# A change to a kernel

A Trainium2 kernel in raw Bass. Each change is traced through the code before it is run; then its result is given, and at the end why.

## The inputs

From the reference program:

~~~python
kernel_name = 'mk_adj_preln_d1_adj_r2_10f0ae'
_drawn_inputs = setup_inputs
def setup_inputs(seed: int=0):
    np.random.seed(seed)
    _w = jnp.asarray
    def _rec_inputs():
        import jax
        import jax.numpy as jnp
        _gk = jax.random.key(seed)
        x = -0.0001538 + 1 * jax.random.normal(jax.random.fold_in(_gk, 1), (128, 128, 384), jnp.float32)
        _w = (1.0 + jnp.arange(128, dtype=jnp.float32)) ** (-0.5)
        _w = _w / _w.mean()
        _pij = jnp.clip(0.125 * _w[:, None] * _w[None, :], 0.0, 1.0)
        _a = jax.random.uniform(jax.random.fold_in(_gk, 2), (128, 128, 128)) < _pij
        _a = jnp.logical_or(_a, jnp.swapaxes(_a, -1, -2))
        _a = jnp.logical_or(_a, jnp.eye(128, dtype=bool))
        _af = _a.astype(jnp.float32)
        _af = _af * jax.random.uniform(jax.random.fold_in(_gk, 3), (128, 128, 128), jnp.float32, 0.05, 4.42607)
        adj = _af
        return (x, adj)
    x, adj = _rec_inputs()
    def _L0_gnn_setup():
        import jax, jax.numpy as jnp
        import numpy as np
        NUM_HEADS = 12
        HIDDEN = 384
        HEAD = HIDDEN // NUM_HEADS
        SCALE = HIDDEN ** (-0.5)
        key = jax.random.key(seed)
        ks = jax.random.split(key, 8)
        B, N = (16, 256)
        std = HIDDEN ** (-0.5)
        return {'x': jax.random.normal(ks[0], (B, N, HIDDEN), dtype=jnp.float32), 'encoding_bias': jax.random.normal(ks[1], (B, N, N), dtype=jnp.float32), 'Wq': jax.random.normal(ks[2], (HIDDEN, HIDDEN), dtype=jnp.float32) * std, 'Wk': jax.random.normal(ks[3], (HIDDEN, HIDDEN), dtype=jnp.float32) * std, 'Wv': jax.random.normal(ks[4], (HIDDEN, HIDDEN), dtype=jnp.float32) * std, 'bv': jax.random.normal(ks[5], (HIDDEN,), dtype=jnp.float32) * 0.01, 'Wo': jax.random.normal(ks[6], (HIDDEN, HIDDEN), dtype=jnp.float32) * std, 'bo': jax.random.normal(ks[7], (HIDDEN,), dtype=jnp.float32) * 0.01}
    _L0_gnn_all = _L0_gnn_setup()
    _L0_gnn_in = {k: v for k, v in _L0_gnn_all.items() if k in ('Wq', 'Wk', 'Wv', 'bv', 'Wo', 'bo')}
    del _L0_gnn_all
    return {'x': x, 'adj': adj, 'L0_gnn_Wq': _L0_gnn_in['Wq'], 'L0_gnn_Wk': _L0_gnn_in['Wk'], 'L0_gnn_Wv': _L0_gnn_in['Wv'], 'L0_gnn_bv': _L0_gnn_in['bv'], 'L0_gnn_Wo': _L0_gnn_in['Wo'], 'L0_gnn_bo': _L0_gnn_in['bo']}
def setup_inputs(seed=0):
    import zlib
    import numpy as np
    out = dict(_drawn_inputs(seed))
    spreads = {}
    factors = {'L0_gnn_Wq': 3.928, 'L0_gnn_Wk': 3.898, 'L0_gnn_bv': 5.599, 'L0_gnn_bo': 6.18}
    for name, (base, spread) in spreads.items():
        noise = np.random.default_rng([zlib.crc32(name.encode()), seed]).standard_normal(out[name].shape)
        drawn = base * np.exp(spread * noise) if base else spread * noise
        out[name] = jnp.asarray(drawn.astype(out[name].dtype))
    for name, factor in factors.items():
        out[name] = (out[name] * factor).astype(out[name].dtype)
    return out
~~~

## The kernel

This version passes the check below.

~~~python
from contextlib import ExitStack
import concourse.bass as bass
from concourse import mybir
F32 = mybir.dt.float32
F32R = mybir.dt.float32r
ALU = mybir.AluOpType
ACT = mybir.ActivationFunctionType
AX_X = mybir.AxisListType.X
HEADS = 12
PAIR = 2
RING = 4
X_RING = 12
V_RING = 8
ASIDE_RING = 3
EPS = 1e-5
DMA = 16
SQUARE = 32
BANKS = 4
USES = ["av", "h_t", "qk0", "o", "qk1", "qk2", "v"]
AHEAD = {"av": -4, "h_t": 4, "o": -4, "v": 2}
EXP_ORDER = [t * 4 + j for half in (0, 2) for t in range(3) for j in (half, half + 1)]
def turn(step, name):
    return step * len(USES) + USES.index(name)
def first_of(step):
    return step - step % PAIR
def attention_layer(nc, x, adj, wq_t, wk_t, wv_t, wo_t, bv, bo, out):
    graphs, nodes, width = x.shape
    head = width // HEADS
    tiles = width // 128
    quads = 128 // head
    scale = float(width) ** -0.5
    squares = nodes // SQUARE
    qk_tiles = 2 * tiles
    halves = 2
    def there(graph):
        return 0 <= graph < graphs
    def landed(graph, ring):
        return DMA * (graph // ring + 1)
    def wait(eng, semaphore, value):
        if value > 0:
            eng.wait_ge(semaphore, value)
    with ExitStack() as ctx:
        def sb(name, shape, dtype=F32):
            return ctx.enter_context(nc.sbuf_tensor(name, [128, *shape], dtype))
        def sem(name):
            return ctx.enter_context(nc.semaphore(name))
        identity = sb("identity", [128])
        minus_half = sb("minus_half", [1])
        minus_one = sb("minus_one", [1])
        eps_column = sb("eps_column", [1])
        bv_rows = sb("bv_rows", [width])
        bo_rows = sb("bo_rows", [width])
        w_names = ["q", "k", "v", "o"]
        w_full = {n: sb(f"w_{n}", [tiles, width]) for n in w_names}
        w_hi = {n: sb(f"w_{n}_hi", [tiles, width], F32R) for n in w_names}
        w_lo = {n: sb(f"w_{n}_lo", [tiles, width], F32R) for n in w_names}
        x_in = sb("x_in", [X_RING, width])
        x_bo = sb("x_bo", [RING, width])
        adj_in = sb("adj_in", [RING, nodes])
        out_rows = sb("out_rows", [RING, width])
        bn_parts = sb("bn_parts", [RING, 6])
        mean_var = sb("mean_var", [RING, 2])
        var_eps = sb("var_eps", [RING, 1])
        minus_mean = sb("minus_mean", [RING, 1])
        rstd = sb("rstd", [RING, 1])
        h_rows = sb("h_rows", [2, width])
        h_hi = sb("h_hi", [2, tiles, PAIR, nodes], F32R)
        h_lo = sb("h_lo", [2, tiles, PAIR, nodes], F32R)
        qk_t = sb("qk_t", [2, qk_tiles, PAIR, nodes])
        v_rows = sb("v_rows", [V_RING, width])
        scores = sb("scores", [2, tiles, quads, nodes])
        minus_max = sb("minus_max", [2, tiles, quads])
        max_abs = sb("max_abs", [2, HEADS])
        probs = sb("probs", [2, HEADS, nodes])
        sums = sb("sums", [2, HEADS])
        inverse = sb("inverse", [2, HEADS])
        factor = sb("factor", [2, HEADS])
        turned = sb("turned", [2, squares, HEADS, SQUARE])
        attn_t = sb("attn_t", [2, squares, HEADS, SQUARE])
        o_hi = sb("o_hi", [2, tiles, nodes], F32R)
        o_lo = sb("o_lo", [2, tiles, nodes], F32R)
        aside = [nc.dram_tensor(f"aside{n}", [128, HEADS * nodes], F32, kind="Internal").ap()
                 for n in range(ASIDE_RING)]
        ps_scores = [ctx.enter_context(nc.psum_tensor(f"ps_scores{j}", [128, 512], F32))
                     for j in range(quads)]
        ps_turn = [ctx.enter_context(nc.psum_tensor(f"ps_turn{n}", [128, 512], F32))
                   for n in range(BANKS)]
        s_weights = {n: sem(f"s_weights_{n}") for n in w_names}
        s_bo = sem("s_bo")
        s_bv = sem("s_bv")
        s_x = [sem(f"s_x{s}") for s in range(X_RING)]
        s_adj = [sem(f"s_adj{s}") for s in range(RING)]
        s_stored = [sem(f"s_stored{s}") for s in range(RING)]
        s_aside = [sem(f"s_aside{s}") for s in range(ASIDE_RING)]
        s_moved = [sem(f"s_moved{s}") for s in range(2)]
        s_blank = sem("s_blank")
        s_constants = sem("s_constants")
        s_small = sem("s_small")
        s_h = sem("s_h")
        s_x_bo = sem("s_x_bo")
        s_attn = sem("s_attn")
        s_h_t = sem("s_h_t")
        s_qk = sem("s_qk")
        s_v = sem("s_v")
        s_scores = sem("s_scores")
        s_av = sem("s_av")
        s_o = sem("s_o")
        s_w_hi = sem("s_w_hi")
        s_h_hi = sem("s_h_hi")
        s_qk_out = sem("s_qk_out")
        s_exp = sem("s_exp")
        s_v_raw = sem("s_v_raw")
        s_o_hi = sem("s_o_hi")
        s_w_lo = sem("s_w_lo")
        s_parts = sem("s_parts")
        s_stats = sem("s_stats")
        s_h_lo = sem("s_h_lo")
        s_v_out = sem("s_v_out")
        s_biased = sem("s_biased")
        s_abs = sem("s_abs")
        s_inverse = sem("s_inverse")
        s_factor = sem("s_factor")
        s_turned = sem("s_turned")
        s_o_lo = sem("s_o_lo")
        s_out = sem("s_out")
        block = ctx.enter_context(nc.Block())
        def rows(dram, graph):
            return dram[bass.ds(graph, 1), :, :].rearrange("g n d -> n (g d)")
        def in_bank(step, name):
            return ps_turn[turn(step, name) % BANKS]
        def by_tile(bank):
            return bank[:, 0:width].rearrange("p (t n) -> p t n", t=tiles)
        @block.sync
        def _(sp):
            def load_x(graph):
                wait(sp, s_x_bo, graph - X_RING + 1)
                place = graph % X_RING
                sp.dma_start(x_in[:, place, :], rows(x, graph)).then_inc(s_x[place], DMA)
            def load_adj(graph):
                wait(sp, s_biased, quads * (graph - RING + 1))
                place = graph % RING
                sp.dma_start(adj_in[:, place, :], rows(adj, graph)).then_inc(s_adj[place], DMA)
            def store(graph):
                place = graph % RING
                sp.wait_ge(s_out, graph + 1)
                sp.dma_start(rows(out, graph), out_rows[:, place, :]).then_inc(s_stored[place], DMA)
            def put_aside(graph):
                place = graph % ASIDE_RING
                sp.wait_ge(s_turned, graph + 1)
                if there(graph - ASIDE_RING):
                    sp.wait_ge(s_moved[(graph - ASIDE_RING) % 2], landed(graph - ASIDE_RING, 2))
                places = aside[place].rearrange("(j a) (i f) -> i a j f", j=squares, i=squares)
                for i in range(squares):
                    sp.dma_start(places[i], turned[i * SQUARE:(i + 1) * SQUARE, graph % 2, :, :, :].rearrange(
                        "a j h n -> a j (h n)")).then_inc(s_aside[place], DMA)
            def step(s):
                if there(s + 3):
                    load_adj(s + 3)
                if there(s - 4):
                    store(s - 4)
                if there(s + 10):
                    load_x(s + 10)
                if there(s - 1):
                    put_aside(s - 1)
            def load_weights(n, w):
                sp.dma_start(w_full[n][:], w.rearrange("(t p) n -> p t n", p=128)).then_inc(s_weights[n], DMA)
            load_x(0)
            load_x(1)
            load_x(2)
            load_weights("q", wq_t)
            load_weights("k", wk_t)
            load_x(3)
            load_weights("v", wv_t)
            sp.dma_start(bv_rows[:], bv.partition_broadcast(128)).then_inc(s_bv, DMA)
            load_x(4)
            load_adj(0)
            load_x(5)
            load_adj(1)
            sp.dma_start(bo_rows[:], bo.partition_broadcast(128)).then_inc(s_bo, DMA)
            load_weights("o", wo_t)
            load_adj(2)
            for graph in range(6, 10):
                load_x(graph)
            for s in range(graphs + 4):
                step(s)
            for place in range(RING):
                sp.wait_ge(s_stored[place], DMA * (graphs // RING))
        @block.gpsimd
        def _(pool):
            def scale_of_h(graph):
                place = graph % RING
                pool.wait_ge(s_stats, graph + 1)
                nc.gpsimd.tensor_tensor(var_eps[:, place, :], mean_var[:, place, 1:2], eps_column[:],
                                        ALU.add).then_inc(s_small, 1)
                nc.gpsimd.tensor_tensor(minus_mean[:, place, :], mean_var[:, place, 0:1], minus_one[:],
                                        ALU.mult).then_inc(s_small, 1)
            def root_of_h(graph):
                place = graph % RING
                pool.wait_ge(s_small, 3 * graph + 2)
                nc.gpsimd.tensor_tensor(rstd[:, place, :], var_eps[:, place, :], minus_half[:],
                                        ALU.pow).then_inc(s_small, 1)
            def make_h(graph):
                pool.wait_ge(s_small, 3 * graph + 3)
                wait(pool, s_h_t, graph - 1)
                nc.gpsimd.tensor_scalar(h_rows[:, graph % 2, :], x_in[:, graph % X_RING, :],
                                        minus_mean[:, graph % RING, :], rstd[:, graph % RING, :],
                                        ALU.add, ALU.mult).then_inc(s_h, 1)
            def add_bo(graph):
                if graph == 0:
                    pool.wait_ge(s_bo, DMA)
                wait(pool, s_out, graph - RING + 1)
                nc.gpsimd.tensor_tensor(x_bo[:, graph % RING, :], x_in[:, graph % X_RING, :], bo_rows[:],
                                        ALU.add).then_inc(s_x_bo, 1)
            def normalise(graph):
                pool.wait_ge(s_factor, graph + 1)
                b = graph % 2
                for t in range(tiles):
                    of = slice(t * quads, (t + 1) * quads)
                    nc.gpsimd.tensor_tensor(
                        probs[:, b, of, :], probs[:, b, of, :],
                        factor[:, b, of].unsqueeze(2).to_broadcast([128, quads, nodes]),
                        ALU.mult).then_inc(s_attn, 1)
            def bias_v(graph):
                if graph == 0:
                    pool.wait_ge(s_bv, DMA)
                pool.wait_ge(s_v_raw, graph + 1)
                nc.gpsimd.tensor_tensor(v_rows[:, graph % V_RING, :], v_rows[:, graph % V_RING, :],
                                        bv_rows[:], ALU.add).then_inc(s_v_out, 1)
            def step(s):
                if there(s - 1):
                    normalise(s - 1)
                if there(s + 6):
                    scale_of_h(s + 6)
                if there(s + 5):
                    make_h(s + 5)
                if there(s + 6):
                    root_of_h(s + 6)
                if there(s - 2):
                    add_bo(s - 2)
                if there(s + 1):
                    bias_v(s + 1)
            nc.gpsimd.memset(identity[:], 0.0).then_inc(s_blank, 1)
            nc.gpsimd.memset(minus_half[:], -0.5).then_inc(s_constants, 1)
            nc.gpsimd.memset(minus_one[:], -1.0).then_inc(s_constants, 1)
            nc.gpsimd.memset(eps_column[:], EPS).then_inc(s_constants, 1)
            pool.wait_ge(s_blank, 1)
            nc.gpsimd.affine_select(out=identity[:], in_=identity[:], compare_op=ALU.not_equal,
                                    fill=1.0, base=0, pattern=[[-1, 128]],
                                    channel_multiplier=1).then_inc(s_constants, 1)
            pool.wait_ge(s_constants, 4)
            for s in range(-6, graphs + 2):
                step(s)
        @block.tensor
        def _(pe):
            def made(step, name):
                if name in AHEAD:
                    return there(step + AHEAD[name])
                return there(first_of(step) + PAIR)
            def bank(s, name):
                before = turn(s, name) - BANKS
                while before >= turn(-4, USES[0]):
                    step, n = before // len(USES), USES[before % len(USES)]
                    if made(step, n):
                        if n == "av":
                            pe.wait_ge(s_o_lo, step + AHEAD[n] + 1)
                        elif n == "o":
                            pe.wait_ge(s_out, step + AHEAD[n] + 1)
                        elif n == "h_t":
                            pe.wait_ge(s_h_lo, step + AHEAD[n] + 1)
                        elif n == "v":
                            pe.wait_ge(s_v_raw, step + AHEAD[n] + 1)
                        else:
                            pe.wait_ge(s_qk_out, tiles * (step + PAIR) + int(n[-1]) + 1)
                        break
                    before -= BANKS
                return in_bank(s, name)
            def split_product(ps, left, right):
                parts = [(0, 0), (0, 1), (1, 0)]
                for t in range(tiles):
                    for n, (a, b) in enumerate(parts):
                        last = nc.tensor.matmul(ps, left(a, t), right(b, t), start=(t == 0 and n == 0),
                                                stop=(t == tiles - 1 and n == len(parts) - 1))
                return last
            def wait_for_weight(graph, n):
                if graph == 0:
                    pe.wait_ge(s_w_lo, w_names.index(n) + 1)
            def transpose_h(s):
                graph = s + AHEAD["h_t"]
                ps = bank(s, "h_t")
                pe.wait_ge(s_h, graph + 1)
                for t in range(tiles):
                    last = nc.tensor.transpose(ps[:, t * nodes:(t + 1) * nodes],
                                               h_rows[:, graph % 2, t * 128:(t + 1) * 128], identity[:])
                last.then_inc(s_h_t, 1)
            def project_qk(s, n):
                first = first_of(s) + PAIR
                tile = s % PAIR * tiles + n
                buffer = first // PAIR % 2
                ps = bank(s, f"qk{n}")
                pe.wait_ge(s_h_lo, first + PAIR)
                name, c = w_names[tile // tiles], tile % tiles
                wait_for_weight(first, name)
                split_product(ps[:, 0:PAIR * nodes],
                              lambda a, t: (w_hi, w_lo)[a][name][:, t, c * 128:(c + 1) * 128],
                              lambda b, t: (h_hi, h_lo)[b][:, buffer, t, :, :]).then_inc(s_qk, 1)
            def project_v(s):
                graph = s + AHEAD["v"]
                buffer = graph // PAIR % 2
                ps = bank(s, "v")
                pe.wait_ge(s_h_lo, graph + 1)
                wait_for_weight(graph, "v")
                split_product(ps[:, 0:width],
                              lambda a, t: (h_hi, h_lo)[a][:, buffer, t, graph % PAIR, :],
                              lambda b, t: (w_hi, w_lo)[b]["v"][:, t, :]).then_inc(s_v, 1)
            def make_scores(graph):
                buffer = graph // PAIR % 2
                pe.wait_ge(s_qk_out, tiles * (first_of(graph) + PAIR))
                for t in range(tiles):
                    for j in range(quads):
                        if t == 0:
                            wait(pe, s_biased, quads * (graph - 1) + j + 1)
                        of = slice(j * head, (j + 1) * head)
                        last = nc.tensor.matmul(ps_scores[j][:, t * nodes:(t + 1) * nodes],
                                                qk_t[of, buffer, t, graph % PAIR, :],
                                                qk_t[of, buffer, tiles + t, graph % PAIR, :],
                                                start=True, stop=True)
                        if t == tiles - 1:
                            last.then_inc(s_scores, 1)
            def attend(s):
                graph = s + AHEAD["av"]
                ps = bank(s, "av")
                pe.wait_ge(s_moved[graph % 2], landed(graph, 2))
                pe.wait_ge(s_v_out, graph + 1)
                for t in range(tiles):
                    for j in range(quads):
                        c = (t * quads + j) * head
                        last = nc.tensor.matmul(ps[j * head:(j + 1) * head, t * nodes:(t + 1) * nodes],
                                                v_rows[:, graph % V_RING, c:c + head],
                                                attn_t[:, graph % 2, :, t * quads + j, :],
                                                start=True, stop=True)
                last.then_inc(s_av, 1)
            def project_out(s):
                graph = s + AHEAD["o"]
                ps = bank(s, "o")
                pe.wait_ge(s_o_lo, graph + 1)
                wait_for_weight(graph, "o")
                split_product(ps[:, 0:width],
                              lambda a, t: (o_hi, o_lo)[a][:, graph % 2, t, :],
                              lambda b, t: (w_hi, w_lo)[b]["o"][:, t, :]).then_inc(s_o, 1)
            def step(s):
                pair_ahead = there(first_of(s) + PAIR)
                if there(s - 4):
                    attend(s)
                if there(s):
                    make_scores(s)
                if there(s + 4):
                    transpose_h(s)
                if pair_ahead:
                    project_qk(s, 0)
                if there(s - 4):
                    project_out(s)
                if pair_ahead:
                    project_qk(s, 1)
                    project_qk(s, 2)
                if there(s + 2):
                    project_v(s)
            pe.wait_ge(s_constants, 4)
            for s in range(-4, graphs + 4):
                step(s)
        @block.scalar
        def _(act):
            def round_weight(n):
                act.wait_ge(s_weights[n], DMA)
                nc.scalar.activation(w_hi[n][:], w_full[n][:], ACT.Copy,
                                     scale=scale if n == "q" else 1.0).then_inc(s_w_hi, 1)
            def round_h(s):
                graph = s + AHEAD["h_t"]
                first = first_of(graph)
                act.wait_ge(s_h_t, graph + 1)
                wait(act, s_qk, tiles * (first - PAIR))
                wait(act, s_v, first - PAIR)
                nc.scalar.activation(h_hi[:, graph // PAIR % 2, :, graph % PAIR, :],
                                     by_tile(in_bank(s, "h_t")), ACT.Relu).then_inc(s_h_hi, 1)
            def copy_qk(s, n):
                first = first_of(s) + PAIR
                tile = s % PAIR * tiles + n
                act.wait_ge(s_qk, tiles * first + tile + 1)
                wait(act, s_scores, quads * (first - PAIR))
                nc.scalar.activation(qk_t[:, first // PAIR % 2, tile, :, :],
                                     in_bank(s, f"qk{n}")[:, 0:PAIR * nodes].rearrange(
                                         "p (g n) -> p g n", g=PAIR),
                                     ACT.Copy).then_inc(s_qk_out, 1)
            def copy_v(s):
                graph = s - 1 + AHEAD["v"]
                act.wait_ge(s_v, graph + 1)
                wait(act, s_av, graph - V_RING + 1)
                nc.scalar.activation(v_rows[:, graph % V_RING, :], in_bank(s - 1, "v")[:, 0:width],
                                     ACT.Copy).then_inc(s_v_raw, 1)
            def exponentials(graph, places):
                b = graph % 2
                for place in places:
                    h = EXP_ORDER[place]
                    if place == 0:
                        wait(act, s_turned, graph - 1)
                    if place % (HEADS // halves) == 0:
                        act.wait_ge(s_biased, quads * graph
                                    + quads // halves * (place // (HEADS // halves) + 1))
                    last = nc.scalar.activation(probs[:, b, h, :], scores[:, b, h // quads, h % quads, :],
                                                ACT.Exp, scale=-1.0,
                                                bias=minus_max[:, b, h // quads, h % quads:h % quads + 1],
                                                accum_out=sums[:, b, h:h + 1])
                    if place == HEADS - 1:
                        last.then_inc(s_exp, 1)
            def fetch(graph):
                b = graph % 2
                place = graph % ASIDE_RING
                act.wait_ge(s_aside[place], squares * landed(graph, ASIDE_RING))
                wait(act, s_av, graph - 1)
                act.dma_start(attn_t[:, b, :, :, :].rearrange("p i h n -> p (i h n)"),
                             aside[place]).then_inc(s_moved[b], DMA)
            def round_o(s):
                graph = s + AHEAD["av"]
                act.wait_ge(s_av, graph + 1)
                wait(act, s_o, graph - 1)
                nc.scalar.activation(o_hi[:, graph % 2, :, :], by_tile(in_bank(s, "av")),
                                     ACT.Copy).then_inc(s_o_hi, 1)
            def step(s):
                pair_ahead = there(first_of(s) + PAIR)
                if there(s - 1):
                    exponentials(s - 1, (11,))
                if there(s - 3):
                    fetch(s - 3)
                if there(s - 4):
                    round_o(s)
                if there(s + 1):
                    copy_v(s)
                if there(s + 4):
                    round_h(s)
                if there(s):
                    exponentials(s, (0,))
                if pair_ahead:
                    copy_qk(s, 0)
                if there(s):
                    exponentials(s, range(1, 7))
                if pair_ahead:
                    copy_qk(s, 1)
                if there(s):
                    exponentials(s, (7, 8))
                if pair_ahead:
                    copy_qk(s, 2)
                if there(s):
                    exponentials(s, (9, 10))
            for s in range(-4, graphs + 4):
                if s < -1:
                    round_weight("qkv"[s + 4])
                step(s)
                if s == 0:
                    round_weight("o")
        @block.vector
        def _(dve):
            def rest_of_weight(n):
                dve.wait_ge(s_w_hi, w_names.index(n) + 1)
                if n == "q":
                    nc.vector.scalar_tensor_tensor(out=w_lo[n][:], in0=w_full[n][:], scalar=scale,
                                                   in1=w_hi[n][:].bitcast(F32), op0=ALU.mult,
                                                   op1=ALU.subtract).then_inc(s_w_lo, 1)
                else:
                    nc.vector.tensor_tensor(w_lo[n][:], w_full[n][:], w_hi[n][:].bitcast(F32),
                                            ALU.subtract).then_inc(s_w_lo, 1)
            def statistics(graph):
                place = graph % X_RING
                dve.wait_ge(s_x[place], landed(graph, X_RING))
                nc.vector.bn_stats(bn_parts[:, graph % RING, :], x_in[:, place, :]).then_inc(s_parts, 1)
            def mean(graph):
                place = graph % RING
                dve.wait_ge(s_parts, graph + 1)
                wait(dve, s_h, graph - RING + 1)
                nc.vector.bn_aggr(mean_var[:, place, :], bn_parts[:, place, :]).then_inc(s_stats, 1)
            def rest_of_h(s):
                graph = s + AHEAD["h_t"]
                of = (slice(None), graph // PAIR % 2, slice(None), graph % PAIR, slice(None))
                dve.wait_ge(s_h_hi, graph + 1)
                nc.vector.scalar_tensor_tensor(
                    out=h_lo[of], in0=by_tile(in_bank(s, "h_t")), scalar=0.0,
                    in1=h_hi[of].bitcast(F32), op0=ALU.max, op1=ALU.subtract).then_inc(s_h_lo, 1)
            def bias_scores(graph, j):
                place = graph % RING
                if j == 0:
                    dve.wait_ge(s_adj[place], landed(graph, RING))
                    wait(dve, s_exp, graph - 1)
                dve.wait_ge(s_scores, quads * graph + j + 1)
                for t in range(tiles):
                    last = nc.vector.tensor_tensor_reduce(
                        out=scores[:, graph % 2, t, j, :], in0=ps_scores[j][:, t * nodes:(t + 1) * nodes],
                        in1=adj_in[:, place, :], scale=-1.0, scalar=3.0e38, op0=ALU.add, op1=ALU.min,
                        accum_out=minus_max[:, graph % 2, t, j:j + 1])
                last.then_inc(s_biased, 1)
            def zero_rows(graph):
                of = scores[:, graph % 2, :, :, :].rearrange("p t j m -> p (t j) m")
                dve.wait_ge(s_biased, quads * (graph + 1))
                nc.vector.tensor_reduce(max_abs[:, graph % 2, :], of, AX_X, ALU.max,
                                        apply_absolute_value=True).then_inc(s_abs, 1)
            def turn_squares(graph):
                b = graph % 2
                dve.wait_ge(s_attn, tiles * (graph + 1))
                if there(graph - 2):
                    dve.wait_ge(s_aside[(graph - 2) % ASIDE_RING], squares * landed(graph - 2, ASIDE_RING))
                nc.vector.transpose(turned[:, b, :, :, :].rearrange("p j h n -> p h j n"),
                                    probs[:, b, :, :].rearrange("p h (j n) -> p h j n", j=squares)
                                    ).then_inc(s_turned, 1)
            def invert(graph):
                b = graph % 2
                dve.wait_ge(s_exp, graph + 1)
                nc.vector.reciprocal(inverse[:, b, :], sums[:, b, :]).then_inc(s_inverse, 1)
            def factors(graph):
                b = graph % 2
                dve.wait_ge(s_inverse, graph + 1)
                dve.wait_ge(s_abs, graph + 1)
                wait(dve, s_attn, tiles * (graph - 1))
                nc.vector.scalar_tensor_tensor(out=factor[:, b, :], in0=max_abs[:, b, :], scalar=0.0,
                                               in1=inverse[:, b, :], op0=ALU.is_gt,
                                               op1=ALU.mult).then_inc(s_factor, 1)
            def rest_of_o(s):
                graph = s + AHEAD["av"]
                dve.wait_ge(s_o_hi, graph + 1)
                nc.vector.tensor_tensor(o_lo[:, graph % 2, :, :], by_tile(in_bank(s, "av")),
                                        o_hi[:, graph % 2, :, :].bitcast(F32),
                                        ALU.subtract).then_inc(s_o_lo, 1)
            def make_out(s):
                graph = s + AHEAD["o"]
                place = graph % RING
                dve.wait_ge(s_o, graph + 1)
                dve.wait_ge(s_x_bo, graph + 1)
                wait(dve, s_stored[place], DMA * (graph // RING))
                nc.vector.tensor_tensor(out_rows[:, place, :], in_bank(s, "o")[:, 0:width],
                                        x_bo[:, place, :], ALU.add).then_inc(s_out, 1)
            def step(s):
                if there(s - 1):
                    invert(s - 1)
                if there(s + 7):
                    statistics(s + 7)
                if there(s - 1):
                    factors(s - 1)
                if there(s + 7):
                    mean(s + 7)
                if there(s - 4):
                    rest_of_o(s)
                if there(s):
                    for j in range(quads):
                        bias_scores(s, j)
                if there(s + 4):
                    rest_of_h(s)
                if there(s - 1):
                    turn_squares(s - 1)
                if there(s - 4):
                    make_out(s)
                if there(s):
                    zero_rows(s)
            def first_statistics(graph):
                statistics(graph)
                mean(graph)
            for graph in range(3):
                first_statistics(graph)
            rest_of_weight("q")
            rest_of_h(-4)
            first_statistics(3)
            first_statistics(4)
            rest_of_weight("k")
            rest_of_h(-3)
            first_statistics(5)
            rest_of_weight("v")
            rest_of_h(-2)
            for s in range(-1, graphs + 4):
                step(s)
                if s == 0:
                    rest_of_weight("o")
_INS = ["x", "adj", "L0_gnn_Wq", "L0_gnn_Wk", "L0_gnn_Wv", "L0_gnn_Wo", "L0_gnn_bv", "L0_gnn_bo"]
def kernel(**inputs):
    import numpy as np
    import concourse.bacc as bacc
    from concourse.bass_utils import run_bass_kernel_spmd
    nc = bacc.Bacc("TRN2", target_bir_lowering=False, num_devices=1)
    arrays, args = {}, []
    for name in _INS:
        a = np.asarray(inputs[name])
        if "_W" in name:
            a = a.T
        a = np.ascontiguousarray(a)
        arrays[f"in_{name}"] = a
        args.append(nc.dram_tensor(f"in_{name}", a.shape, mybir.dt.from_np(a.dtype), kind="ExternalInput").ap())
    shape = inputs["x"].shape
    args.append(nc.dram_tensor("out_rows_dram", shape, F32, kind="ExternalOutput").ap())
    attention_layer(nc, *args)
    r = run_bass_kernel_spmd(nc, [arrays], core_ids=[0])
    return r.results[0]["out_rows_dram"]
~~~

## The check

Each version is built for the chip and then run in the instruction-level simulator with its race detector on. The run must end, and the outputs must be finite and agree with the reference within bounds. A version can fail by a data race, a semaphore race, a deadlock, NaN or inf, wrong values, a read of memory that it has not written, or a refusal by the build. The simulator fills memory that was never written with NaN and refuses most reads of bytes that still belong to an earlier tile.

## Change 1, to the kernel above

~~~diff
--- before.py
+++ after.py
@@ -18,6 +18,8 @@
 BANKS = 4
 USES = ["av", "h_t", "qk0", "o", "qk1", "qk2", "v"]
 AHEAD = {"av": -4, "h_t": 4, "o": -4, "v": 2}
+BY_PE = 2
+LAST_TILES = (0, 2, 1)
 EXP_ORDER = [t * 4 + j for half in (0, 2) for t in range(3) for j in (half, half + 1)]
 def turn(step, name):
     return step * len(USES) + USES.index(name)
@@ -93,6 +95,7 @@
         s_stored = [sem(f"s_stored{s}") for s in range(RING)]
         s_aside = [sem(f"s_aside{s}") for s in range(ASIDE_RING)]
         s_moved = [sem(f"s_moved{s}") for s in range(2)]
+        s_fetched_last = sem("s_fetched_last")
         s_blank = sem("s_blank")
         s_constants = sem("s_constants")
         s_small = sem("s_small")
@@ -123,11 +126,22 @@
         s_turned = sem("s_turned")
         s_o_lo = sem("s_o_lo")
         s_out = sem("s_out")
+        s_last_scaled = sem("s_last_scaled")
+        s_last_t = sem("s_last_t")
+        s_last_dve = sem("s_last_dve")
+        s_last_act = sem("s_last_act")
         block = ctx.enter_context(nc.Block())
         def rows(dram, graph):
             return dram[bass.ds(graph, 1), :, :].rearrange("g n d -> n (g d)")
         def in_bank(step, name):
-            return ps_turn[turn(step, name) % BANKS]
+            if step < graphs:
+                return ps_turn[turn(step, name) % BANKS]
+            begin = turn(graphs - 1, "av") + 1
+            return ps_turn[(begin - step % 2 if name == "av" else begin + 1 + step % 2) % BANKS]
+        def squares_of(bank):
+            return bank[:].rearrange("p (h i a) -> p i h a", h=quads, i=squares)
+        def attn_tile(graph, t):
+            return attn_t[:, graph % 2, :, t * quads:(t + 1) * quads, :]
         def by_tile(bank):
             return bank[:, 0:width].rearrange("p (t n) -> p t n", t=tiles)
         @block.sync
@@ -162,6 +176,12 @@
                     load_x(s + 10)
                 if there(s - 1):
                     put_aside(s - 1)
+            def fetch_last(graph):
+                place = graph % ASIDE_RING
+                sp.wait_ge(s_aside[place], squares * landed(graph, ASIDE_RING))
+                sp.wait_ge(s_av, graph - 1)
+                sp.dma_start(attn_t[:, graph % 2, :, :, :].rearrange("p i h n -> p (i h n)"),
+                             aside[place]).then_inc(s_fetched_last, DMA)
             def load_weights(n, w):
                 sp.dma_start(w_full[n][:], w.rearrange("(t p) n -> p t n", p=128)).then_inc(s_weights[n], DMA)
             load_x(0)
@@ -181,8 +201,13 @@
             load_adj(2)
             for graph in range(6, 10):
                 load_x(graph)
-            for s in range(graphs + 4):
+            for s in range(graphs - BY_PE):
                 step(s)
+            put_aside(graphs - BY_PE - 1)
+            store(graphs - BY_PE - 4)
+            fetch_last(graphs - BY_PE - 1)
+            for graph in range(graphs - BY_PE - 3, graphs):
+                store(graph)
             for place in range(RING):
                 sp.wait_ge(s_stored[place], DMA * (graphs // RING))
         @block.gpsimd
@@ -220,6 +245,13 @@
                         probs[:, b, of, :], probs[:, b, of, :],
                         factor[:, b, of].unsqueeze(2).to_broadcast([128, quads, nodes]),
                         ALU.mult).then_inc(s_attn, 1)
+            def normalise_last(graph, t):
+                pool.wait_ge(s_factor, graph + 1)
+                of = slice(t * quads, (t + 1) * quads)
+                nc.gpsimd.tensor_tensor(
+                    probs[:, graph % 2, of, :], probs[:, graph % 2, of, :],
+                    factor[:, graph % 2, of].unsqueeze(2).to_broadcast([128, quads, nodes]),
+                    ALU.mult).then_inc(s_attn, 1)
             def bias_v(graph):
                 if graph == 0:
                     pool.wait_ge(s_bv, DMA)
@@ -248,8 +280,11 @@
                                     fill=1.0, base=0, pattern=[[-1, 128]],
                                     channel_multiplier=1).then_inc(s_constants, 1)
             pool.wait_ge(s_constants, 4)
-            for s in range(-6, graphs + 2):
+            for s in range(-6, graphs):
                 step(s)
+            add_bo(graphs - 2)
+            add_bo(graphs - 1)
+            normalise_last(graphs - 1, LAST_TILES[-1])
         @block.tensor
         def _(pe):
             def made(step, name):
@@ -257,6 +292,15 @@
                     return there(step + AHEAD[name])
                 return there(first_of(step) + PAIR)
             def bank(s, name):
+                if s >= graphs:
+                    if s - 2 >= graphs:
+                        if name == "av":
+                            pe.wait_ge(s_o_lo, s - 2 + AHEAD[name] + 1)
+                        else:
+                            pe.wait_ge(s_out, s - 2 + AHEAD[name] + 1)
+                    elif name == "o":
+                        pe.wait_ge(s_out, graphs - 4)
+                    return in_bank(s, name)
                 before = turn(s, name) - BANKS
                 while before >= turn(-4, USES[0]):
                     step, n = before // len(USES), USES[before % len(USES)]
@@ -326,19 +370,65 @@
                                                 start=True, stop=True)
                         if t == tiles - 1:
                             last.then_inc(s_scores, 1)
+            def attend_tile(graph, ps, t):
+                for j in range(quads):
+                    c = (t * quads + j) * head
+                    last = nc.tensor.matmul(ps[j * head:(j + 1) * head, t * nodes:(t + 1) * nodes],
+                                            v_rows[:, graph % V_RING, c:c + head],
+                                            attn_t[:, graph % 2, :, t * quads + j, :],
+                                            start=True, stop=True)
+                return last
             def attend(s):
                 graph = s + AHEAD["av"]
                 ps = bank(s, "av")
-                pe.wait_ge(s_moved[graph % 2], landed(graph, 2))
+                if graph < graphs - BY_PE - 1:
+                    pe.wait_ge(s_moved[graph % 2], landed(graph, 2))
+                elif graph < graphs - BY_PE:
+                    pe.wait_ge(s_fetched_last, DMA)
+                else:
+                    pe.wait_ge(s_last_dve, tiles)
                 pe.wait_ge(s_v_out, graph + 1)
                 for t in range(tiles):
-                    for j in range(quads):
-                        c = (t * quads + j) * head
-                        last = nc.tensor.matmul(ps[j * head:(j + 1) * head, t * nodes:(t + 1) * nodes],
-                                                v_rows[:, graph % V_RING, c:c + head],
-                                                attn_t[:, graph % 2, :, t * quads + j, :],
-                                                start=True, stop=True)
+                    last = attend_tile(graph, ps, t)
                 last.then_inc(s_av, 1)
+            def turn_tile(graph, t, ps):
+                for j in range(quads):
+                    last = nc.tensor.transpose(ps[:, j * nodes:(j + 1) * nodes],
+                                               probs[:, graph % 2, t * quads + j, :], identity[:])
+                last.then_inc(s_last_t, 1)
+            def turn_attn(graph):
+                pe.wait_ge(s_biased, quads * graphs)
+                for t in range(tiles):
+                    pe.wait_ge(s_attn, tiles * graph + t + 1)
+                    turn_tile(graph, t, ps_scores[t])
+            def turn_last(graph):
+                for n, t in enumerate(LAST_TILES):
+                    if t == LAST_TILES[-1]:
+                        pe.wait_ge(s_attn, tiles * graph + 1)
+                    else:
+                        pe.wait_ge(s_last_scaled, n + 1)
+                    wait(pe, s_last_dve, n)
+                    turn_tile(graph, t, ps_scores[(n + tiles) % quads])
+            def attend_last(s):
+                graph = s + AHEAD["av"]
+                ps = bank(s, "av")
+                pe.wait_ge(s_v_out, graph + 1)
+                for n, t in enumerate(LAST_TILES):
+                    if n % 2:
+                        pe.wait_ge(s_last_dve, tiles + 1)
+                    else:
+                        pe.wait_ge(s_last_act, n // 2 + 1)
+                    attend_tile(graph, ps, t).then_inc(s_av, 1)
+            def project_last(s):
+                graph = s + AHEAD["o"]
+                ps = bank(s, "o")
+                for n, t in enumerate(LAST_TILES):
+                    pe.wait_ge(s_o_lo, graph + n + 1)
+                    for m, (a, b) in enumerate([(0, 0), (0, 1), (1, 0)]):
+                        last = nc.tensor.matmul(ps[:, 0:width], (o_hi, o_lo)[a][:, graph % 2, t, :],
+                                                (w_hi, w_lo)[b]["o"][:, t, :], start=(n == 0 and m == 0),
+                                                stop=(n == tiles - 1 and m == 2))
+                last.then_inc(s_o, 1)
             def project_out(s):
                 graph = s + AHEAD["o"]
                 ps = bank(s, "o")
@@ -365,8 +455,18 @@
                 if there(s + 2):
                     project_v(s)
             pe.wait_ge(s_constants, 4)
-            for s in range(-4, graphs + 4):
+            for s in range(-4, graphs):
                 step(s)
+            attend(graphs)
+            turn_attn(graphs - 2)
+            project_out(graphs)
+            attend(graphs + 1)
+            project_out(graphs + 1)
+            attend(graphs + 2)
+            turn_last(graphs - 1)
+            project_out(graphs + 2)
+            attend_last(graphs + 3)
+            project_last(graphs + 3)
         @block.scalar
         def _(act):
             def round_weight(n):
@@ -424,6 +524,21 @@
                 wait(act, s_o, graph - 1)
                 nc.scalar.activation(o_hi[:, graph % 2, :, :], by_tile(in_bank(s, "av")),
                                      ACT.Copy).then_inc(s_o_hi, 1)
+            def copy_last(graph, n):
+                t = LAST_TILES[n]
+                act.wait_ge(s_last_t, tiles + n + 1)
+                act.wait_ge(s_av, graph - 1)
+                nc.scalar.activation(attn_tile(graph, t), squares_of(ps_scores[(n + tiles) % quads]),
+                                     ACT.Copy).then_inc(s_last_act, 1)
+            def round_last(s):
+                graph = s + AHEAD["av"]
+                for n, t in enumerate(LAST_TILES):
+                    act.wait_ge(s_av, graph + n + 1)
+                    if n == 0:
+                        wait(act, s_o, graph - 1)
+                    nc.scalar.activation(o_hi[:, graph % 2, t, :],
+                                         in_bank(s, "av")[:, t * nodes:(t + 1) * nodes],
+                                         ACT.Copy).then_inc(s_o_hi, 1)
             def step(s):
                 pair_ahead = there(first_of(s) + PAIR)
                 if there(s - 1):
@@ -450,12 +565,23 @@
                     copy_qk(s, 2)
                 if there(s):
                     exponentials(s, (9, 10))
-            for s in range(-4, graphs + 4):
+            for s in range(-4, graphs - 1):
                 if s < -1:
                     round_weight("qkv"[s + 4])
                 step(s)
                 if s == 0:
                     round_weight("o")
+            exponentials(graphs - 2, (11,))
+            fetch(graphs - 4)
+            round_o(graphs - 1)
+            exponentials(graphs - 1, range(0, 6))
+            round_o(graphs)
+            exponentials(graphs - 1, range(6, 12))
+            round_o(graphs + 1)
+            copy_last(graphs - 1, 0)
+            copy_last(graphs - 1, 2)
+            round_o(graphs + 2)
+            round_last(graphs + 3)
         @block.vector
         def _(dve):
             def rest_of_weight(n):
@@ -534,6 +660,31 @@
                 wait(dve, s_stored[place], DMA * (graph // RING))
                 nc.vector.tensor_tensor(out_rows[:, place, :], in_bank(s, "o")[:, 0:width],
                                         x_bo[:, place, :], ALU.add).then_inc(s_out, 1)
+            def copy_attn(graph):
+                dve.wait_ge(s_av, graph - 1)
+                for t in range(tiles):
+                    dve.wait_ge(s_last_t, t + 1)
+                    nc.vector.tensor_copy(attn_tile(graph, t), squares_of(ps_scores[t])).then_inc(s_last_dve, 1)
+            def normalise_last(graph, t):
+                dve.wait_ge(s_factor, graph + 1)
+                of = slice(t * quads, (t + 1) * quads)
+                nc.vector.tensor_tensor(
+                    probs[:, graph % 2, of, :], probs[:, graph % 2, of, :],
+                    factor[:, graph % 2, of].unsqueeze(2).to_broadcast([128, quads, nodes]),
+                    ALU.mult).then_inc(s_last_scaled, 1)
+            def copy_last(graph, n):
+                dve.wait_ge(s_last_t, tiles + n + 1)
+                dve.wait_ge(s_av, graph - 1)
+                nc.vector.tensor_copy(attn_tile(graph, LAST_TILES[n]),
+                                      squares_of(ps_scores[(n + tiles) % quads])).then_inc(s_last_dve, 1)
+            def rest_of_last(s):
+                graph = s + AHEAD["av"]
+                for n, t in enumerate(LAST_TILES):
+                    dve.wait_ge(s_o_hi, graph + n + 1)
+                    nc.vector.tensor_tensor(o_lo[:, graph % 2, t, :],
+                                            in_bank(s, "av")[:, t * nodes:(t + 1) * nodes],
+                                            o_hi[:, graph % 2, t, :].bitcast(F32),
+                                            ALU.subtract).then_inc(s_o_lo, 1)
             def step(s):
                 if there(s - 1):
                     invert(s - 1)
@@ -570,10 +721,31 @@
             first_statistics(5)
             rest_of_weight("v")
             rest_of_h(-2)
-            for s in range(-1, graphs + 4):
+            for s in range(-1, graphs - 1):
                 step(s)
                 if s == 0:
                     rest_of_weight("o")
+            invert(graphs - 2)
+            factors(graphs - 2)
+            rest_of_o(graphs - 1)
+            for j in range(quads):
+                bias_scores(graphs - 1, j)
+            make_out(graphs - 1)
+            zero_rows(graphs - 1)
+            rest_of_o(graphs)
+            copy_attn(graphs - 2)
+            invert(graphs - 1)
+            factors(graphs - 1)
+            for t in LAST_TILES[:-1]:
+                normalise_last(graphs - 1, t)
+            rest_of_o(graphs + 1)
+            make_out(graphs)
+            copy_last(graphs - 1, 1)
+            rest_of_o(graphs + 2)
+            make_out(graphs + 1)
+            rest_of_last(graphs + 3)
+            make_out(graphs + 2)
+            make_out(graphs + 3)
 _INS = ["x", "adj", "L0_gnn_Wq", "L0_gnn_Wk", "L0_gnn_Wv", "L0_gnn_Wo", "L0_gnn_bv", "L0_gnn_bo"]
 def kernel(**inputs):
     import numpy as np
~~~

### Trace

1. The diff in order.
   - Constants `BY_PE = 2`, `LAST_TILES = (0, 2, 1)`; five new semaphores.
   - `in_bank` is remapped for steps >= `graphs`; `squares_of` and `attn_tile` are views.
   - SP: loop cut to 126 steps, `fetch_last` into `attn_t`, then the remaining stores.
   - Pool: loop ends at 127, then two `add_bo` and `normalise_last` on `probs`.
   - PE: `bank` gets tail waits; transposes of `probs` into `ps_scores`; `attend_last` and `project_last` work tile by tile.
   - ACT: `copy_last`, `round_last`, and a hand-ordered tail.
   - DVE: `copy_attn`, `normalise_last`, `copy_last`, `rest_of_last`, and a hand-ordered tail.

2. Banks, with graphs = 128. `begin` = 127*7+1 = 890. For av, steps 128 to 131 give banks 2, 1, 2, 1. For o they give 3, 0, 3, 0.
   - Bank 2 was last used by av of step 126 (turn 882, graph 122); `project_out(126)` already made PE wait for `s_o_lo` >= 123.
   - Bank 1 was last used by av of step 127 (turn 889, graph 123); `project_out(127)` waited for 124.
   - Bank 3 was last used by qk1 of step 125 (turn 879). `make_scores(126)` waited for `s_qk_out` >= 384, which covers it.
   - Bank 0 held o of step 127, graph 123; `pe.wait_ge(s_out, graphs - 4)` is 124, the right count.
   - Steps 130 and 131 wait for `s_o_lo` 125 and 126, and for `s_out` 125 and 126. Reuse between steps is ordered.

3. SP. Its loop ends at s = 125 with `put_aside(124)` and `store(121)`. All x and adj loads up to 127 fall inside it. `put_aside(125)` needs `s_turned` >= 126, supplied by DVE step 126. `fetch_last(125)` waits for `s_aside[2]` >= 4*16*42; graphs 2, 5, ..., 125 are 42, so only the full total meets it. Its `s_av` >= 124 frees `attn_t[:, 1]` from graph 123. Stores 122 to 127 follow in order, giving 32 per place.

4. Does the PE transpose match the layout of the DRAM route? There the aside partition is `(j a)`, the key, and the free order is query block, head, query within block. `turn_tile` writes ps[key, j*128 + query]. `squares_of` splits 4*4*32 = 512 as `(h i a)` and returns i, h, a. `attn_tile` has order i, h, a too. Values match, and all 128 partitions are covered.

5. Graph 126. Pool's `normalise(126)` at s = 127 raises `s_attn` to 381. `turn_attn` waits for 379, 380, 381, and for `s_biased` >= 512, so `ps_scores` is fully consumed. `copy_attn` waits for `s_av` >= 125, so graph 124 has released `attn_t[:, 0]`. `attend(130)` waits for `s_last_dve` >= 3. Only DVE raises that semaphore.

6. Graph 127. `exponentials(127)` waits for `s_turned` >= 126, which `turn_squares(125)` supplies, so `probs[:, 1]` is free. DVE scales tiles 0 and 2 after `s_factor` >= 128; Pool scales tile 1 and raises `s_attn` to 382, the value `turn_last` waits for. The transposes use `ps_scores` 3, 0 and 1. Bank 3 is free by step 5's `s_biased` wait; banks 0 and 1 have been read, since `s_last_dve` reached 3 before `attend(130)`. ACT copies tiles 0 and 1, DVE copies tile 2, each after `s_av` >= 126, so graph 125 is finished with `attn_t[:, 1]`. Each copy is given its bank alone.

7. Could the hand order deadlock?
   - DVE `rest_of_o(127)` needs ACT `round_o(127)`, behind `fetch(124)`, which needs `s_turned` 125 through SP and `s_av` 123. Both come earlier.
   - DVE `copy_last(127, 1)` needs `s_last_t` >= 5; PE gets there with `s_last_scaled` = 2, already posted, and `s_o_lo` 126 from `rest_of_o(129)`.
   - ACT `copy_last(127, 2)` needs `s_last_t` >= 6, hence `s_attn` 382, hence `add_bo(127)` with `s_out` >= 124, posted by `make_out(127)`.
   - `attend_last` needs `s_last_act` 1, `s_last_dve` 4 and `s_last_act` 2; all are posted before ACT or DVE waits on its result.
   
   No cycle appears.

8. Operands. The DVE and ACT copies read fp32 PSUM and write fp32 SBUF. Pool's new work touches only SBUF. PE transposes fp32 through `identity`. PSUM remains 4 + 4 banks and no SBUF tensor is added. `o_hi[:, 1]` is rewritten after `s_o` >= 126, so graph 125's projection is done. Nothing here is refused.

9. `attend_last(131)`: `ps` is bank 1 of `ps_turn` for all three tiles. `attend_tile(graph, ps, t).then_inc(s_av, 1)` gives 128 after tile 0, 129 after tile 2, 130 after tile 1. ACT's `round_last` starts at `act.wait_ge(s_av, graph + n + 1)` = 128 and reads columns 0:128 of bank 1. What holds PE's tile 2 matmuls, to columns 256:384 of that bank, away from this read? Their only wait is `pe.wait_ge(s_last_dve, tiles + 1)`, met by DVE's `copy_last(127, 1)`, which does not depend on `round_last`. PE never waits for `s_o_hi`. The columns are disjoint but the bank and all four quadrants are shared: the four j blocks cover partitions 0 to 127, and ACT reads all 128.

10. Is disjointness enough? The Trainium skill's PSUM page says two different engines must be kept apart by bank and quadrant rather than by address: overlapping accesses at disjoint columns also raise the collision error, and read against read counts. So the PE write beside the ACT read is a conflict.

11. The same bank has another pair. After `s_o_hi` >= 128, DVE's `rest_of_last` reads columns 0:128. ACT's next `round_last` read of columns 256:384 waits only for `s_av` >= 129, not for `s_o_lo`. PE's write of tile 1 also waits only for `s_last_act` >= 2, so it can meet DVE's read. In the normal `attend`, one increment follows all tiles and DVE's `rest_of_o` waits for ACT's whole read, so this sharing is new.

12. `project_last` also consumes tiles piecemeal, but its bank 0 is read only after the single `s_o` increment. Its `start` falls on the first matmul only, and `s_o_lo` 128, 129, 130 track `LAST_TILES`. No conflict there.

13. Weighing. Slots, counts, layout and order of progress hold up, and byte addresses are disjoint in steps 9 and 11. The fault found is unordered PE, ACT and DVE access to one PSUM bank in the last graph. Its overlap is likely, because PE proceeds straight to the next tile. The remaining doubt is whether the race detector judges by bank or by bytes; by bank, the forecast is a PSUM bank conflict at `attend_last` and `round_last`.

Verdict before the run: it fails with a data race (chance of passing: 30 in 100).

### Result

The version failed with a data race.

~~~text
PsumBankConflict: PSUM bank conflict (core 0): Activation READ(ps_turn1) and the earlier PE WRITE(ps_turn1) both use PSUM bank 5, partitions 0-31, and nothing orders them: the earlier instruction is PE instruction #9228 and engine Activation is only synchronized with PE instructions through #9223.
Prior Instruction I-15420 :  PE Matmult wait:S[s_last_act]>=2 out=[dt.float32@ps_turn1_set+128:[[512, 32], [1, 128]]] in=[dt.float32@attn_t_set+1664:[[3072, 128], [384, 4], [1, 32]], dt.float32@v_rows_set+2816:[[3072, 128], [1, 32]]] start_tensor_calc=True stop_tensor_calc=True tile_size=(128, 32) tile_position=(0, 0) 
Current Instruction I-20145 : ACT Activation wait:S[s_o]>=126 out=[dt.float32r@o_hi_set+384:[[768, 128], [1, 128]]] in=[dt.float32@ps_turn1_set:[[512, 128], [1, 128]], 0, 1, 0] func=ActivationFunctionType.Copy  update:S[s_o_hi]++1
~~~

## Trying a fix

Steps 9 and 10 found this fault; step 11 adds the DVE pair. PE #9228 writes `ps_turn1` (PSUM bank 5) at +128, tile 1, beside ACT's `round_last` read into `o_hi` +384; ACT is ordered only through #9223. Separate banks keep the tile-wise overlap.

~~~diff
--- before.py
+++ after.py
@@ -412,5 +412,4 @@
             def attend_last(s):
                 graph = s + AHEAD["av"]
-                ps = bank(s, "av")
                 pe.wait_ge(s_v_out, graph + 1)
                 for n, t in enumerate(LAST_TILES):
@@ -419,5 +418,5 @@
                     else:
                         pe.wait_ge(s_last_act, n // 2 + 1)
-                    attend_tile(graph, ps, t).then_inc(s_av, 1)
+                    attend_tile(graph, ps_scores[(n + tiles) % quads], t).then_inc(s_av, 1)
             def project_last(s):
                 graph = s + AHEAD["o"]
@@ -538,5 +537,5 @@
                         wait(act, s_o, graph - 1)
                     nc.scalar.activation(o_hi[:, graph % 2, t, :],
-                                         in_bank(s, "av")[:, t * nodes:(t + 1) * nodes],
+                                         ps_scores[(n + tiles) % quads][:, t * nodes:(t + 1) * nodes],
                                          ACT.Copy).then_inc(s_o_hi, 1)
             def step(s):
@@ -683,5 +682,5 @@
                     dve.wait_ge(s_o_hi, graph + n + 1)
                     nc.vector.tensor_tensor(o_lo[:, graph % 2, t, :],
-                                            in_bank(s, "av")[:, t * nodes:(t + 1) * nodes],
+                                            ps_scores[(n + tiles) % quads][:, t * nodes:(t + 1) * nodes],
                                             o_hi[:, graph % 2, t, :].bitcast(F32),
                                             ALU.subtract).then_inc(s_o_lo, 1)
~~~

Tiles 0, 2, 1 go to `ps_scores` 3, 0, 1. The existing waits for `s_last_act` 1, `s_last_dve` 4 and `s_last_act` 2 show that each bank's transpose has been copied out. `s_av` and `s_o_hi` then order ACT and DVE on it. The dropped `s_o_lo` wait is covered by `project_out(130)`, which waited for 127. No count or space changes; the remaining risk is a later fault that this one hid. Chance of passing: 90 in 100.

The patched version passed the check.

The run bears out that separate banks cure the fault; the patched version was not run on a chip. PE's tile writes may still overlap ACT's and DVE's reads of earlier tiles, no order is added, and no part of the change is given up. The hunk in `rest_of_last` was not tested alone. `ps_scores[2]`, read before `s_last_dve` reached 3, could also have held a tile.

## Why change 1 failed

The rule is by bank and quadrant, whatever the columns; the Trainium skill's PSUM page gives it, and the message applies it. In the kernel before the change, `attend` posted `s_av` once after all tiles, and DVE's `rest_of_o` followed ACT's whole read. A chip would be harmed if the accesses overlap in time: the page reports the collision error and mostly wrong read data, disjoint columns included.

The trace in hindsight. Step 9 decided it, with step 10 giving the rule. Step 9 set ACT's first read against tile 2's matmuls; the message names a tile 1 matmul, which is unordered with that read for the same reason. The result settles step 13's doubt: the detector judges by bank. Step 11's further pairs, DVE's read with ACT's read and with PE's tile 1 write, did not appear in the message; the patched version lacks them, since each tile has its own bank.

To carry over. When one completion increment is split into one per tile so that readers start early, check whether the remaining writes and the other engines' reads still share a PSUM bank and quadrant with no wait ordering them, since disjoint columns do not separate them.
